# A change to a kernel

A Trainium2 kernel in raw Bass. Each change is traced through the code before it is run; then its result is given, and at the end why.

## The inputs

From the reference program:

~~~python
kernel_name = 'mk_gnn_resnorm_d1_gnn_r64_c692fb'
_drawn_inputs = setup_inputs
def setup_inputs(seed: int=0):
    np.random.seed(seed)
    _w = jnp.asarray
    def _rec_inputs():
        import jax
        import jax.numpy as jnp
        _gk = jax.random.key(seed)
        x = -0.000202 + 1 * jax.random.normal(jax.random.fold_in(_gk, 1), (50000, 64), jnp.float32)
        src = jax.random.randint(jax.random.fold_in(_gk, 2), (25000,), 0, 50000, jnp.int32)
        dst = jnp.minimum((50000 * jax.random.uniform(jax.random.fold_in(_gk, 3), (25000,)) ** 2.0).astype(jnp.int32), 49999)
        _o = jnp.argsort(dst, stable=True)
        src = src[_o]
        dst = dst[_o]
        edge_attr_64 = -6.74381e-05 + 0.999835 * jax.random.normal(jax.random.fold_in(_gk, 12), (25000, 64), jnp.float32)
        edge_type_10 = jax.random.randint(jax.random.fold_in(_gk, 13), (25000,), 0, 10, jnp.int32)
        return (x, src, dst, edge_attr_64, edge_type_10)
    x, src, dst, edge_attr_64, edge_type_10 = _rec_inputs()
    def _L0_gnn_setup():
        import jax, jax.numpy as jnp
        import numpy as np
        NEG_SLOPE = 0.01
        N_NODES = 100000
        N_EDGES = 1250000
        N_REL = 10
        D = 64
        key = jax.random.key(seed)
        ks = jax.random.split(key, 8)
        return {'nfeat': jax.random.normal(ks[0], (N_NODES, D), dtype=jnp.float32), 'efeat': jax.random.normal(ks[1], (N_EDGES, D), dtype=jnp.float32), 'relation_weight': jax.random.normal(ks[2], (N_REL, D, D), dtype=jnp.float32) * (1.0 / np.sqrt(D)), 'res_fc_w': jax.random.normal(ks[3], (D, D), dtype=jnp.float32) * (1.0 / np.sqrt(D)), 'res_fc2_w': jax.random.normal(ks[4], (D, D), dtype=jnp.float32) * (1.0 / np.sqrt(D)), 'src': jax.random.randint(ks[5], (N_EDGES,), 0, N_NODES, dtype=jnp.int32), 'dst': jnp.sort(jax.random.randint(ks[6], (N_EDGES,), 0, N_NODES, dtype=jnp.int32)), 'etype': jax.random.randint(ks[7], (N_EDGES,), 0, N_REL, dtype=jnp.int32)}
    _L0_gnn_all = _L0_gnn_setup()
    _L0_gnn_in = {k: v for k, v in _L0_gnn_all.items() if k in ('relation_weight', 'res_fc_w', 'res_fc2_w')}
    del _L0_gnn_all
    return {'x': x, 'src': src, 'dst': dst, 'edge_attr_64': edge_attr_64, 'edge_type_10': edge_type_10, 'L0_gnn_relation_weight': _L0_gnn_in['relation_weight'], 'L0_gnn_res_fc_w': _L0_gnn_in['res_fc_w'], 'L0_gnn_res_fc2_w': _L0_gnn_in['res_fc2_w']}
def setup_inputs(seed=0):
    import zlib
    import numpy as np
    out = dict(_drawn_inputs(seed))
    spreads = {}
    factors = {}
    for name, (base, spread) in spreads.items():
        noise = np.random.default_rng([zlib.crc32(name.encode()), seed]).standard_normal(out[name].shape)
        drawn = base * np.exp(spread * noise) if base else spread * noise
        out[name] = jnp.asarray(drawn.astype(out[name].dtype))
    for name, factor in factors.items():
        out[name] = (out[name] * factor).astype(out[name].dtype)
    return out
~~~

## The kernel

This version passes the check below. Parts that the changes do not touch are left out, as marked.

~~~python
from contextlib import ExitStack
import concourse.bass as bass
from concourse import mybir
ALU = mybir.AluOpType
ACT = mybir.ActivationFunctionType
AX = mybir.AxisListType
F32 = mybir.dt.float32
I32 = mybir.dt.int32
U8 = mybir.dt.uint8
P = 128
DMA = 16
COLS = 8
QUAD = 4
# ... lines 14 to 18 left out
RX = 13
RT = 2
RM = 4
RE = 3
RS = 4
RI = 4
# ... lines 25 to 28 left out
def wait(eng, sem, value):
    if value > 0:
        eng.wait_ge(sem, value)
def gnn_resnorm(nc, x, src, dst, eattr, etype, relw, resw, resw2, out):
    N, D = x.shape
    E = src.shape[0]
    R = relw.shape[0]
    T = -(-E // P)
    NS = -(-T // COLS)
# ... lines 38 to 45 left out
    def cols(s):
        return min(COLS, T - s * COLS)
    def groups(s):
        return cols(s) // QUAD
    G_BEFORE = [0]
    for s in range(NS):
        G_BEFORE.append(G_BEFORE[-1] + groups(s))
    Q_BEFORE = [2 * n for n in G_BEFORE]
    C_BEFORE = [QUAD * n for n in G_BEFORE]
    def tiles(s):
        return [d for d in range(3 * s + 3, 3 * s + 6) if 0 <= d < ND]
    LAST = NS + 3
    TR_DENSE, TR_PAIR, tr_uses = {}, {}, 0
    for s in range(-1, LAST + 1):
        for d in tiles(s)[0:1]:
            TR_DENSE[d], tr_uses = tr_uses, tr_uses + 1
        if 0 <= s - 2 < NS:
            for g in range(groups(s - 2)):
# ... lines 64 to 69 stand in the diff
    def columns(s):
        return [(j, side) for side in range(2) for j in range(cols(s)) if not (s in ROW_BLOCKS and (j, side) == (cols(s) - 1, 1))]
    E_NEED, e_count = [], [0] * RE
    for s in range(NS):
        e_count[s % RE] += (3 if s * COLS < LASTC else 2) * DMA
        E_NEED.append(e_count[s % RE])
    hist = nc.dram_tensor("hist", [P * T, D], F32).ap()
    typ_d = nc.dram_tensor("typ_d", [T, P], F32).ap()
    with ExitStack() as ctx:
        def sb(name, shape, dt=F32):
            return ctx.enter_context(nc.sbuf_tensor(name, shape, dt))
        def ps(name, shape):
            return ctx.enter_context(nc.psum_tensor(name, shape, F32))
        def sem(name):
            return ctx.enter_context(nc.semaphore(name))
        def sems(name, n):
            return [sem(f"{name}{i}") for i in range(n)]
        ident = sb("ident", [P, P])
        before = sb("before", [P, P])
        ones2 = sb("ones2", [P, 2])
        eps_t = sb("eps_t", [P, 1])
        w_rel = sb("w_rel", [P, R, D])
# ... lines 92 to 94 left out
        ends_i = sb("ends_i", [P, 2, T], I32)
        next_i = sb("next_i", [P, 2], I32)
        type_i = sb("type_i", [P, T], I32)
        type_f = sb("type_f", [P, T])
        type_T = sb("type_T", [P, 2, P])
        dst_f0 = sb("dst_f0", [P, T + 1])
        dst_f = sb("dst_f", [P, T + 1])
        same = sb("same", [P, T])
        start = sb("start", [P, T])
        row_i = sb("row_i", [P, T], I32)
        inf_f = sb("inf_f", [P, T + 1])
        sel = sb("sel", [P, T])
        scr = sb("scr", [P, T])
        m_all = sb("m_all", [P, T + 1])
        s_all = sb("s_all", [P, T + 1])
# ... lines 110 to 119 stand in the diff
        prod = sb("prod", [P, 512])
        wx = sb("wx", [P, COLS, D])
        delta = sb("delta", [P, 2, 2, COLS])
        wd = sb("wd", [P, 2, 2, COLS])
        rs = sb("rs", [P, 2, COLS])
        x_in = sb("x_in", [P, RI, 512])
        dT = sb("dT", [P, 2, 512])
        rd = sb("rd", [P, 2, 512])
        sqd = sb("sqd", [P, 2, 512])
        zd = sb("zd", [P, RZ, 512])
        zsd = sb("zsd", [P, DR])
        o_t = sb("o_t", [P, RO, 512])
        ssq = sb("ssq", [P, 2, 4, COLS])
# ... lines 133 to 148 left out
        xT_ps = ps("xT_ps", [P, COLS * P])
        t_ps = ps("t_ps", [P, 512])
        h_ps = ps("h_ps", [P, 512])
        tr_ps = ps("tr_ps", [P, 512])
        y_ps = ps("y_ps", [P, 1024])
        s_ps = ps("s_ps", [P, 512])
        YQ = 256
        consts, ident_done, before_done, pbase_done = sem("consts"), sem("ident_done"), sem("before_done"), sem("pbase_done")
        src_in, dst_in, far_set, type_in, next_in, w_in = sem("src_in"), sem("dst_in"), sem("far_set"), sem("type_in"), sem("next_in"), sem("w_in")
        next_set, resT, typeT_done, typeT_out, typ_saved = (
            sem("next_set"), sem("resT"), sem("typeT_done"), sem("typeT_out"), sem("typ_saved"))
        dst_cast, dst_masked, last_done, setup_w, setup_t, setup_d, setup_m = (
            sem("dst_cast"), sem("dst_masked"), sem("last_done"), sem("setup_w"), sem("setup_t"), sem("setup_d"), sem("setup_m"))
# ... lines 162 to 167 stand in the diff
        hist_stored = sems("hist_stored", RS)
        o_stored = sems("o_stored", RO)
        scattered = sems("scattered", RW)
        xT_done, masked, quad_done, eadd_done = sem("xT_done"), sem("masked"), sem("quad_done"), sem("eadd_done")
        tanh_done, prod_done, att_done, max_done = sem("tanh_done"), sem("prod_done"), sem("att_done"), sem("max_done")
        sub_done, delta_done, exp_done, wx_done = sem("sub_done"), sem("delta_done"), sem("exp_done"), sem("wx_done")
        chain_done, den_done, frec_done = sem("chain_done"), sem("den_done"), sem("frec_done")
        tr_in, tr_out, y_done, relu_done = sem("tr_in"), sem("tr_out"), sem("y_done"), sem("relu_done")
        zadd_done, zsum_done, zmid_done, dsq_done, dred_done = (
            sem("zadd_done"), sem("zsum_done"), sem("zmid_done"), sem("dsq_done"), sem("dred_done"))
        sqrt_done, rec_done, dmul_done = sem("sqrt_done"), sem("rec_done"), sem("dmul_done")
        h_done, uw_done, y12_done, pf_done = sem("h_done"), sem("uw_done"), sem("y12_done"), sem("pf_done")
        l_done, z1_done, z2_done, fsum_done, fsub_done = sem("l_done"), sem("z1_done"), sem("z2_done"), sem("fsum_done"), sem("fsub_done")
        fsq_done, red2_done, fmul_done, xfix_done = sem("fsq_done"), sem("red2_done"), sem("fmul_done"), sem("xfix_done")
        fx_pe, fx_v, fx_act, end_in, fix_out = sem("fx_pe"), sem("fx_v"), sem("fx_act"), sem("end_in"), sem("fix_out")
# ... lines 183 to 193 left out
        def pe_marks():
# ... lines 195 to 198 left out
            for s in range(-1, LAST + 1):
                main, e, f, d = 0 <= s < NS, s - 1, s - 2, tiles(s)
# ... lines 201 to 207 left out
                def quads(first, last):
                    if main:
                        for r in range(first, last):
                            mark(quad_done, s * R + r + 1, 16)
# ... lines 212 to 215 left out
                if main:
                    mark(eadd_done, s + 1, 2 * cols(s))
                if 0 <= e < NS:
                    mark(att_done, e + 1, 2 * cols(e))
# ... lines 220 to 239 left out
                if 0 <= s + 1 < NS:
                    mark(xT_done, s + 2, 2 * cols(s + 1))
# ... lines 242 to 245 left out
        def _(sp):
            def table(dram, tile, done):
                rows = dram[0:(P - 1) * T].rearrange("(p c) -> p c", c=T)
                sp.dma_start(tile[0:A0, 0:T], rows[0:A0, :]).then_inc(done, DMA)
                sp.dma_start(tile[A0:P - 1, 0:T], rows[A0:P - 1, :]).then_inc(done, DMA)
                sp.dma_start(tile[P - 1:P, 0:LASTC], dram[(P - 1) * T:E].rearrange("(a c) -> a c", a=1)).then_inc(done, DMA)
                sp.dma_start(tile[P - 1:P, LASTC:T], dram[0:T - LASTC].rearrange("(a c) -> a c", a=1)).then_inc(done, DMA)
            table(src, ends_i[:, 0, :], src_in)
            table(dst, ends_i[:, 1, :], dst_in)
            def load_x(d):
                if not 0 <= d < ND:
                    return
                if d >= RI:
                    sp.wait_ge(tr_in, TR_DENSE[d - RI] + 1)
                for a, b in x_parts(d):
                    sp.dma_start(x_in[a:b, d % RI, :], x[d * DB + a * DR:d * DB + b * DR, :].rearrange("(p j) f -> p (j f)", j=DR)
                                 ).then_inc(x_loaded[d % RI], DMA)
            def store_o(d):
                sp.wait_ge(dmul_done, d + 1)
                for a, b in x_parts(d):
                    sp.dma_start(out[d * DB + a * DR:d * DB + b * DR, :].rearrange("(p j) f -> p (j f)", j=DR), o_t[a:b, d % RO, :]
                                 ).then_inc(o_stored[d % RO], DMA)
            load_x(0)
            for n, w in enumerate([resw, resw, resw2]):
                sp.dma_start(res_rows[:, n * D:(n + 1) * D], w[:, :]).then_inc(w_in, DMA)
            table(etype, type_i[:, :], type_in)
            for h in range(2):
                sp.dma_start(w_rel[h * D:(h + 1) * D, :, :], relw.rearrange("r i o -> i r o")).then_inc(w_in, DMA)
            heads = dst[T:(P - 1) * T].rearrange("(p c) -> p c", c=T)
            sp.wait_ge(next_set, 1)
            sp.dma_start(next_i[0:P - 2, :], heads[:, 0:2]).then_inc(next_in, DMA)
            sp.dma_start(next_i[P - 2:P - 1, :], dst[(P - 1) * T:(P - 1) * T + 2].rearrange("(a c) -> a c", a=1)).then_inc(next_in, DMA)
# ... lines 278 to 284 stand in the diff
                             ).then_inc(typ_in[s % RT], DMA)
            edge_rows = eattr[0:(P - 1) * T, :].rearrange("(p c) f -> p c f", c=T)
            edge_last = eattr[(P - 1) * T:E, :].rearrange("(a c) f -> a c f", a=1)
            def load_e(s):
                if not 0 <= s < NS:
                    return
                wait(sp, eadd_done, s - RE + 1)
                c0, n = s * COLS, cols(s)
                n2 = min(n, LASTC - c0)
                done = e_in[s % RE]
                sp.dma_start(ea[0:A0, s % RE, 0:n, :], edge_rows[0:A0, c0:c0 + n, :]).then_inc(done, DMA)
                sp.dma_start(ea[A0:P - 1, s % RE, 0:n, :], edge_rows[A0:P - 1, c0:c0 + n, :]).then_inc(done, DMA)
                if n2 > 0:
                    sp.dma_start(ea[P - 1:P, s % RE, 0:n2, :], edge_last[:, c0:c0 + n2, :]).then_inc(done, DMA)
            def store_hist(e):
                sp.wait_ge(chain_done, C_BEFORE[e + 1])
                sp.dma_start(hist.rearrange("(p c) f -> p c f", c=T)[:, e * COLS:e * COLS + cols(e), :],
                             es[:, e % RS, 0:cols(e), :]).then_inc(hist_stored[e % RS], DMA)
            x_bytes = x.rearrange("n f -> (n f)").bitcast(U8)
            ROW = D * 4
# ... lines 305 to 313 stand in the diff
                    return
                s, j = ROW_BLOCKS[k], cols(ROW_BLOCKS[k]) - 1
                if part == 0:
                    sp.wait_ge(at_done, 1)
# ... lines 318 to 324 stand in the diff
                                 x_bytes[bass.DynSlice(at, ROW)].rearrange("(a c) -> a c", a=1)).then_inc(rows_in[k], DMA)
            load_x(1)
            load_x(2)
            load_e(0)
            sp.wait_ge(typeT_out, 2)
            sp.dma_start(typ_d[0:P, :], type_T[:, 0, :]).then_inc(typ_saved, DMA)
            sp.dma_start(typ_d[P:T, :], type_T[0:T - P, 1, :]).then_inc(typ_saved, DMA)
            sp.wait_ge(typ_saved, 2 * DMA)
            load_typ(0)
            load_x(3)
            load_e(1)
            for k in range(len(ROW_BLOCKS)):
                load_ids(k)
# ... lines 338 to 357 left out
        def _(pool):
# ... lines 359 to 366 left out
            (marks, ends), at = pe_marks(), [-1]
            def pace(n, scattered_blocks):
                step_end = ends[min(NS - 1, RW + 4 + scattered_blocks)]
                need = [k for k, (_, _, work) in enumerate(marks) if work <= min(n * PACE - LEAD if n < G_MOVES[NS] else n * PACE_OUT - LEAD_OUT, step_end)]
                if need and need[-1] > at[0]:
                    at[0] = need[-1]
                    pool.wait_ge(marks[at[0]][0], marks[at[0]][1])
            def gather(s):
                wait(pool, z2_done, s - RX + 1)
# ... lines 376 to 387 left out
            pool.affine_select(dst_f[:, :], dst_f[:, :], [[-1, T + 1]], ALU.is_ge, float(FAR),
# ... lines 389 to 395 left out
            def scatter(s):
                pool.wait_ge(fmul_done, s + 1)
                for j in range(cols(s)):
# ... lines 399 to 418 left out
            for k in range(RW):
                pool.wait_ge(scattered[k], sum(cols(s) for s in range(k, NS, RW)) * DMA)
            pool.wait_ge(fix_out, DMA)
        @block.tensor
        def _(pe):
            pe.wait_ge(ident_done, 1)
            pe.wait_ge(w_in, 5 * DMA)
            pe.transpose(s_ps[:, 0:D], res_rows[:, 0:2 * D], ident[0:D, 0:D])
            pe.transpose(s_ps[:, D:2 * D], res_rows[:, D:3 * D], ident[0:D, 0:D]).then_inc(resT, 1)
            pe.wait_ge(setup_t, 2 if T % COLS else 1)
            pe.transpose(y_ps[:, 0:P], type_f[:, 0:P], ident[:, :])
            pe.transpose(y_ps[0:T - P, P:2 * P], type_f[:, P:T], ident[:, :]).then_inc(typeT_done, 1)
            pe.wait_ge(dst_cast, 2)
            pe.matmul(y_ps[:, 512:512 + P], dst_f0[:, T - 1:T].to_broadcast([P, P]), ident[:, :],
                      start=True, stop=True).then_inc(last_done, 1)
            pe.wait_ge(setup_w, 7)
            def turn_in(s):
# ... lines 436 to 442 stand in the diff
                    mm = pe.transpose(xT_ps[:, k * P:(k + 1) * P], xsd[:, s % RX, j, :, :].rearrange("p a f -> p (a f)"),
                                      ident[:, :])
                mm.then_inc(xT_done, 1)
            def scores(e):
                pe.wait_ge(prod_done, e + 1)
                wait(pe, delta_done, e)
                if e >= 2:
                    pe.wait_ge(pf_done, Q_BEFORE[e - 1])
                half = cols(e) // 2
                b = (e % 2) * COLS
                for i in range(half):
                    mm = pe.matmul(s_ps[:, b + 2 * i:b + 2 * i + 2], prod[:, i * P:(i + 1) * P], ones2[:, :],
                                   start=True, stop=True)
                mm.then_inc(att_done, 1)
            def add_edges(s):
                pe.wait_ge(e_in[s % RE], E_NEED[s])
                wait(pe, tanh_done, s)
                half = cols(s) // 2
                for i in range(half):
# ... lines 462 to 478 stand in the diff
                wait(pe, tr_out, TR_DENSE[d])
                for j in range(4):
                    mm = pe.transpose(tr_ps[:, j * P:(j + 1) * P], x_in[:, d % RI, j * P:(j + 1) * P], ident[:, :])
                mm.then_inc(tr_in, 1)
            def dense_y(d):
                pe.wait_ge(tr_out, TR_DENSE[d] + 1)
                wait(pe, zadd_done, d)
                for j in range(4):
                    mm = pe.matmul(y_ps[:, j * 2 * P:(j + 1) * 2 * P], dT[:, d % 2, j * P:(j + 1) * P],
                                   bd_cat.rearrange("p k f -> p (k f)"), start=True, stop=True)
                mm.then_inc(y_done, 1)
            def pair_turn(f, g):
                pe.wait_ge(uw_done, f + 1)
                wait(pe, tr_out, TR_PAIR[f, g])
                for j in range(QUAD):
                    mm = pe.transpose(tr_ps[:, j * P:(j + 1) * P], uw[:, g * QUAD + j, :, :].rearrange("p k f -> p (k f)"),
                                      ident[:, :])
                mm.then_inc(tr_in, 1)
            def pair_y(f, q):
                pe.wait_ge(tr_out, TR_PAIR[f, q // 2] + 1)
                wait(pe, pf_done, Q_BEFORE[f] + q)
                wait(pe, delta_done, min(f + 2, NS))
                for j in range(2):
                    k = (q % 2) * 2 + j
                    mm = pe.matmul(s_ps[:, YQ + j * P:YQ + (j + 1) * P], uwT[:, q // 2, k * P:(k + 1) * P], bd_both[:, :],
                                   start=True, stop=True)
# ... lines 505 to 510 stand in the diff
                quarters = 2 * groups(f) if 0 <= f < NS else 0
                if D0 is not None:
                    dense_turn(D0)
                if main:
                    add_edges(s)
                if 0 <= e < NS:
                    scores(e)
                if D0 is not None:
                    dense_y(D0)
                if main:
                    quad(s, 0)
                if main:
                    quad(s, 1)
                if main:
                    quad(s, 2)
                if main:
                    quad(s, 3)
                if quarters > 0:
                    pair_turn(f, 0)
                if main:
                    quad(s, 4)
                if quarters > 2:
                    pair_turn(f, 1)
                if main:
                    quad(s, 5)
# ... lines 536 to 538 left out
                    dense_turn(D1)
                if main:
                    quad(s, 6)
                if quarters > 1:
                    pair_y(f, 1)
                if D1 is not None:
                    dense_y(D1)
                if main:
                    quad(s, 7)
                if quarters > 2:
                    pair_y(f, 2)
                if D2 is not None:
                    dense_turn(D2)
                if main:
# ... lines 553 to 559 stand in the diff
                    pair_y(f, 3)
                if s == NS + 1:
                    pe.wait_ge(fx_v, 8)
                    pe.transpose(xT_ps[:, 512:512 + P], msk[:, :], ident[:, :]).then_inc(fx_pe, 1)
                    pe.wait_ge(fx_v, 9)
                    pe.wait_ge(chain_done, T)
                    pe.wait_ge(den_done, NS)
                    pe.matmul(xT_ps[:, 0:D], off[:, :], es[:, (NS - 1) % RS, cols(NS - 1) - 1, :], start=True, stop=True)
                    pe.matmul(xT_ps[:, D:D + 1], off[:, :], s_all[:, T:T + 1], start=True, stop=True).then_inc(fx_pe, 1)
                if D2 is not None:
                    dense_y(D2)
                if s == NS + 2:
                    pe.wait_ge(fx_v, 15)
                    pe.transpose(xT_ps[:, 512:512 + P], before[:, :], ident[:, :]).then_inc(fx_pe, 1)
                    pe.wait_ge(fx_act, 3)
                    pe.matmul(xT_ps[:, 0:P], msk[:, :], bd_both[:, :], start=True, stop=True).then_inc(fx_pe, 1)
                if main:
                    quad(s, 9)
                if 0 <= s + 1 < NS:
                    turn_in(s + 1)
        @block.scalar
        def _(act):
            def tanh(e):
                n = cols(e) // 2 * P
# ... lines 584 to 589 stand in the diff
                act.copy(dT[:, d % 2, :], tr_ps[:, :]).then_inc(tr_out, 1)
            def dense_relu(d):
                act.wait_ge(y_done, d + 1)
                wait(act, zadd_done, d - 1)
                act.activation(rd[:, d % 2, :].rearrange("p (j f) -> p j f", j=4),
                               y_ps.rearrange("p (j k f) -> p j k f", j=4, k=2)[:, :, 0, :], ACT.Relu,
                               scale=1.0 - SLOPE).then_inc(relu_done, 1)
            def dense_square(d):
                act.wait_ge(zmid_done, d + 1)
                wait(act, dred_done, d - 1)
                act.activation(sqd[:, d % 2, :], zd[:, d % RZ, :], ACT.Square).then_inc(dsq_done, 1)
            def dense_norm(d):
                s = d // 3
                act.wait_ge(rec_done, s + 1)
                wait(act, o_stored[d % RO], d // RO * DMA)
# ... lines 605 to 608 left out
            def weights(e):
                act.wait_ge(delta_done, e + 1)
                wait(act, den_done, e - 1)
                act.activation(wd[:, e % 2, :, 0:cols(e)], delta[:, e % 2, :, 0:cols(e)], ACT.Exp).then_inc(exp_done, 1)
            def weigh(e, g):
                act.wait_ge(exp_done, e + 1)
                wait(act, chain_done, C_BEFORE[e])
# ... lines 616 to 618 left out
            def heads(f, g):
                act.wait_ge(frec_done, f + 1)
                wait(act, uw_done, f)
# ... lines 622 to 624 left out
            def pair_copy(f, g):
# ... lines 626 to 628 left out
                act.copy(uwT[:, g, :], tr_ps[:, :]).then_inc(tr_out, 1)
            def pair_out(f, q):
                act.wait_ge(y12_done, Q_BEFORE[f] + q + 1)
                wait(act, z1_done, f)
                act.copy(l12[:, 2 * q:2 * q + 2, :, :],
                         s_ps[:, YQ:YQ + 2 * P].rearrange("p (j k f) -> p j k f", j=2, k=2)).then_inc(pf_done, 1)
            def roots(s):
                wait(act, dred_done, min(ND, 3 * s + 3))
                wait(act, red2_done, min(NS, s - 3))
                wait(act, rec_done, s - 1)
                act.activation(sd[:, s % 2, :, :], ssq[:, s % 2, :, :], ACT.Sqrt, scale=1.0 / D, bias=eps_t[:, 0:1]).then_inc(sqrt_done, 1)
                act.activation(fix[:, 15:16], eps_t[:, 0:1], ACT.Exp)
            def final_square(f):
                act.wait_ge(fsub_done, f + 1)
                wait(act, red2_done, f)
                act.activation(sqf[:, 0:cols(f), :], zcf[:, f % 2, 0:cols(f), :], ACT.Square).then_inc(fsq_done, 1)
            def final_out(f, s):
                act.wait_ge(rec_done, s + 1)
                if f >= RW:
                    act.wait_ge(scattered[f % RW], sum(cols(n) for n in range(f % RW, f, RW)) * DMA)
                for j in range(cols(f)):
                    ins = act.activation(out_r[:, f % RW, j, :], zcf[:, f % 2, j, :], ACT.Copy, scale=rstd[:, s % 2, 3, j:j + 1])
                ins.then_inc(fmul_done, 1)
            act.wait_ge(setup_m, 2)
            for s in range(-1, LAST + 1):
                e, f, l, o = s - 1, s - 2, s - 3, s - 4
                D0, D1, D2 = (n if n in tiles(s) else None for n in (3 * s + 3, 3 * s + 4, 3 * s + 5))
                DP = 3 * s + 2 if 3 * s + 2 in tiles(s - 1) else None
                quarters, done = 2 * groups(f) if 0 <= f < NS else 0, tiles(s - 1)
                if 0 <= e < NS:
                    tanh(e)
# ... lines 660 to 665 stand in the diff
                    for g in range(groups(f)):
                        heads(f, g)
                for n in tiles(s - 2)[2:3]:
                    dense_norm(n)
                if D0 is not None:
                    dense_relu(D0)
                if 0 <= e < NS:
                    weights(e)
                    weigh(e, 0)
                if DP is not None:
                    dense_square(DP)
                if 0 <= o - 1 < NS and s <= NS:
                    final_out(o - 1, s - 1)
                if quarters > 0:
                    pair_copy(f, 0)
                if 0 <= e < NS and groups(e) > 1:
                    weigh(e, 1)
                if quarters > 2:
                    pair_copy(f, 1)
                if s >= 0:
                    roots(s)
                if quarters > 0:
# ... lines 688 to 714 left out
                if s == NS + 2:
                    act.wait_ge(fx_pe, 4)
                    act.copy(msk[:, :], xT_ps[:, 512:512 + P]).then_inc(fx_act, 1)
                    act.wait_ge(fx_pe, 5)
                    act.copy(off[:, :], xT_ps[:, 0:P]).then_inc(fx_act, 1)
# ... lines 720 to 729 left out
        def _(v):
# ... lines 731 to 743 left out
            v.memset(inf_f[:, T:T + 1], 0.0)
            v.wait_ge(setup_m, 1)
            v.memset(ones2[0:D, 0:1], 1.0)
            v.memset(ones2[D:P, 1:2], 1.0).then_inc(setup_m, 1)
            v.wait_ge(type_in, 4 * DMA)
            for c0, s_n, half in [(0, T // COLS, COLS // 2), (T // COLS * COLS, 1, T % COLS // 2)]:
                if half:
                    c1 = c0 + s_n * 2 * half
                    v.tensor_copy(type_f[:, c0:c1].rearrange("p (s h i) -> p s i h", h=2, i=half),
                                  type_i[:, c0:c1].rearrange("p (s i h) -> p s i h", h=2, i=half)).then_inc(setup_t, 1)
            v.wait_ge(resT, 1)
            v.wait_ge(setup_w, 2)
            for h in range(2):
# ... lines 757 to 762 stand in the diff
            v.tensor_copy(type_T[:, 0, :], y_ps[:, 0:P]).then_inc(typeT_out, 1)
            v.tensor_copy(type_T[0:T - P, 1, :], y_ps[0:T - P, P:2 * P]).then_inc(typeT_out, 1)
            v.wait_ge(dst_in, 4 * DMA)
            v.wait_ge(next_in, 2 * DMA)
            v.tensor_copy(dst_f0[:, 0:T], ends_i[:, 1, :]).then_inc(dst_cast, 1)
            v.tensor_copy(dst_f0[:, T:T + 1], next_i[:, 0:1]).then_inc(dst_cast, 1)
            def masks_of_ends():
                v.wait_ge(last_done, 1)
                v.wait_ge(before_done, 1)
                v.wait_ge(dst_cast, 2)
                v.scalar_tensor_tensor(msk[:, :], y_ps[:, 512:512 + P], dst_f0[:, 0:1], before[:, :], ALU.is_equal, ALU.mult).then_inc(setup_m, 1)
                v.wait_ge(setup_m, 3)
                v.tensor_scalar(off[:, :], msk[:, :], -1.0, NONE, ALU.add, ALU.mult).then_inc(setup_m, 1)
            def tables():
# ... lines 777 to 782 left out
                v.tensor_scalar(start[:, 1:T], same[:, 0:T - 1], -1.0, BIG, ALU.add, ALU.mult).then_inc(setup_d, 1)
            def rows():
                v.wait_ge(setup_d, 2)
                v.tensor_tensor(scr[:, :], same[:, :], inf_f[:, 0:T], ALU.add).then_inc(setup_d, 1)
                v.tensor_tensor(sel[:, :], inf_f[:, 0:T], same[:, :], ALU.mult).then_inc(setup_d, 1)
                v.wait_ge(setup_d, 5)
                v.scalar_tensor_tensor(row_i[:, :], scr[:, :], float(FAR), dst_f[:, 0:T], ALU.mult, ALU.add)
                v.tensor_reduce(fix[:, 0:1], sel[:, :], AX.X, ALU.add)
                v.tensor_reduce(fix[:, 1:2], inf_f[:, 0:T], AX.X, ALU.add).then_inc(setup_d, 1)
                v.wait_ge(setup_d, 6)
                v.tensor_tensor(fix[:, 2:3], fix[:, 0:1], fix[:, 1:2], ALU.subtract).then_inc(setup_d, 1)
                v.tensor_tensor(sel[:, :], inf_f[:, 0:T], inf_f[:, 1:T + 1], ALU.subtract)
                v.wait_ge(pbase_done, 1)
                v.tensor_tensor(fix_i[:, 0:1], fix[:, 1:2], pbase[:, :], ALU.add)
                v.wait_ge(setup_d, 7)
                v.tensor_scalar(fix[:, 3:4], fix[:, 2:3], 1.0, float(FAR), ALU.add, ALU.mult).then_inc(setup_d, 1)
                v.wait_ge(setup_d, 8)
                v.tensor_tensor(fix_i[:, 1:2], fix[:, 3:4], dst_f[:, 0:1], ALU.add).then_inc(setup_d, 1)
# ... lines 801 to 810 stand in the diff
                v.wait_ge(tanh_done, e + 1)
                wait(v, att_done, e)
                v.tensor_tensor(prod[:, 0:n], t_ps[:, 0:n], g_t[:, 0:n], ALU.mult).then_inc(prod_done, 1)
            def score_max(e):
                c, n = e * COLS, cols(e)
                b = (e % 2) * COLS
                v.wait_ge(att_done, e + 1)
                if e == 0:
                    v.wait_ge(setup_d, 3)
                wait(v, max_done, e)
                v.tensor_tensor_scan(m_all[:, c + 1:c + 1 + n], start[:, c:c + n], s_ps[:, b:b + n],
                                     m_all[:, c:c + 1], ALU.add, ALU.max).then_inc(max_done, 1)
            def differences(e):
                c, n = e * COLS, cols(e)
                b = (e % 2) * COLS
                v.wait_ge(max_done, e + 1)
                wait(v, exp_done, e - 1)
                v.tensor_tensor(delta[:, e % 2, 1, 0:n], m_all[:, c:c + n], m_all[:, c + 1:c + 1 + n], ALU.subtract).then_inc(sub_done, 1)
                v.tensor_tensor(delta[:, e % 2, 0, 0:n], s_ps[:, b:b + n], m_all[:, c + 1:c + 1 + n], ALU.subtract)
            def restarts(e):
                c, n = e * COLS, cols(e)
                v.wait_ge(sub_done, e + 1)
                v.tensor_tensor(delta[:, e % 2, 1, 0:n], delta[:, e % 2, 1, 0:n], start[:, c:c + n], ALU.add).then_inc(delta_done, 1)
            def sum_one(e, j):
                if j >= cols(e):
# ... lines 836 to 838 left out
                wait(v, chain_done, c)
# ... lines 840 to 843 left out
                v.scalar_tensor_tensor(es[:, e % RS, j, :], old, wd[:, e % 2, 1, j:j + 1], wx[:, j, :],
                                       ALU.mult, ALU.add).then_inc(chain_done, 1)
            def sums(e):
                c, n = e * COLS, cols(e)
                v.wait_ge(exp_done, e + 1)
                wait(v, den_done, e)
                v.tensor_tensor_scan(s_all[:, c + 1:c + 1 + n], wd[:, e % 2, 1, 0:n], wd[:, e % 2, 0, 0:n],
                                     s_all[:, c:c + 1], ALU.mult, ALU.add).then_inc(den_done, 1)
            def inverse(e):
                c, n = e * COLS, cols(e)
# ... lines 854 to 857 left out
            def dense_add(d):
                v.wait_ge(relu_done, d + 1)
                wait(v, dmul_done, d - RZ + 1)
# ... lines 861 to 865 left out
            def dense_centre(d):
                v.wait_ge(zsum_done, d + 1)
                z = zd[:, d % RZ, :].rearrange("p (j f) -> p j f", f=D)
                v.scalar_tensor_tensor(z, zsd[:, :].unsqueeze(2).to_broadcast([P, DR, D]), -1.0 / D, z, ALU.mult, ALU.add).then_inc(zmid_done, 1)
            def dense_sum(d):
                v.wait_ge(dsq_done, d + 1)
                wait(v, sqrt_done, d // 3 - 1)
                v.tensor_reduce(ssq[:, d // 3 % 2, d % 3, :], sqd[:, d % 2, :].rearrange("p (j f) -> p j f", f=D), AX.X,
                                ALU.add).then_inc(dred_done, 1)
            def inverse_roots(s):
                v.wait_ge(sqrt_done, s + 1)
                wait(v, fmul_done, s - 5)
                wait(v, dmul_done, min(ND, 3 * (s - 1)))
                v.reciprocal(rstd[:, s % 2, :, :], sd[:, s % 2, :, :]).then_inc(rec_done, 1)
            def pair(f):
                n = cols(f)
# ... lines 882 to 886 left out
                v.tensor_tensor(uw[:, 0:n, 1, :], h_t[:, 0:n, :], xd, ALU.mult).then_inc(uw_done, 1)
            def leaky(f):
                n = cols(f)
                v.wait_ge(pf_done, Q_BEFORE[f + 1])
                l = l12[:, 0:n, :, :].rearrange("p j k f -> p (j k f)")
                v.scalar_tensor_tensor(l, l, SLOPE, l, ALU.mult, ALU.max).then_inc(l_done, 1)
            def final_add(f):
                n = cols(f)
                v.wait_ge(l_done, f + 1)
                v.tensor_tensor(zf[:, 0:n, :], l12[:, 0:n, 0, :], l12[:, 0:n, 1, :], ALU.add).then_inc(z1_done, 1)
            def final_add_x(f):
                n = cols(f)
                v.wait_ge(z1_done, f + 1)
                v.tensor_tensor(zf[:, 0:n, :], zf[:, 0:n, :], xsd[:, f % RX, 0:n, 1, :], ALU.add).then_inc(z2_done, 1)
            def final_sum(f):
                n = cols(f)
                v.wait_ge(z2_done, f + 1)
                v.tensor_reduce(zs[:, 0:n], zf[:, 0:n, :], AX.X, ALU.add).then_inc(fsum_done, 1)
            def final_centre(f):
                n = cols(f)
                v.wait_ge(fsum_done, f + 1)
                wait(v, fmul_done, f - 1)
                v.scalar_tensor_tensor(zcf[:, f % 2, 0:n, :], zs[:, 0:n].unsqueeze(2).to_broadcast([P, n, D]), -1.0 / D,
                                       zf[:, 0:n, :], ALU.mult, ALU.add).then_inc(fsub_done, 1)
            def final_squares(f):
                n = cols(f)
                v.wait_ge(fsq_done, f + 1)
                wait(v, sqrt_done, f + 3)
                v.tensor_reduce(ssq[:, f % 2, 3, 0:n], sqf[:, 0:n, :], AX.X, ALU.add).then_inc(red2_done, 1)
            masks_of_ends()
            for s in range(-1, LAST + 1):
                main, e, f, l = 0 <= s < NS, s - 1, s - 2, s - 3
# ... lines 919 to 925 left out
                if main:
                    mask(s, 0)
                if main:
                    mask(s, 1)
                if on:
                    score_max(e)
                if main:
                    mask(s, 2)
                if on:
                    differences(e)
                if main:
                    mask(s, 3)
                if on:
                    restarts(e)
                if ending:
                    pair(f)
                if DP is not None:
# ... lines 943 to 950 stand in the diff
                    dense_add(D0)
                if on:
# ... lines 953 to 959 stand in the diff
                if D0 is not None:
                    dense_total(D0)
# ... lines 962 to 975 stand in the diff
                    final_centre(l)
                if on:
# ... lines 978 to 984 stand in the diff
                    dense_total(D1)
                if D1 is not None:
                    dense_centre(D1)
                if late:
                    final_squares(l)
                if on:
# ... lines 991 to 997 stand in the diff
                    inverse(e)
                if ending:
                    leaky(f)
                    final_add(f)
                if main:
                    product(s)
                if ending:
                    final_add_x(f)
                if D0 is not None:
                    dense_sum(D0)
                if s == NS:
                    v.wait_ge(max_done, NS)
                    v.tensor_tensor(scr[:, :], sel[:, :], m_all[:, 1:T + 1], ALU.mult).then_inc(fx_v, 1)
# ... lines 1011 to 1013 left out
                    v.tensor_tensor(before[:, :], xT_ps[:, 0:P], msk[:, :], ALU.mult).then_inc(fx_v, 1)
# ... lines 1015 to 1021 left out
                    v.tensor_scalar(fix[:, 5:6], fix[:, 4:5], -1.0, None, ALU.mult).then_inc(fx_v, 1)
                if D1 is not None:
                    dense_sum(D1)
                if s == NS + 1:
                    v.wait_ge(fx_act, 2)
                    v.tensor_tensor(msk[:, :], before[:, :], msk[:, :], ALU.mult).then_inc(fx_v, 1)
                    v.wait_ge(fx_pe, 2)
                    v.tensor_copy(off[:, :], xT_ps[:, 512:512 + P]).then_inc(fx_v, 1)
                    v.tensor_tensor(scr[:, :], sel[:, :], s_all[:, 1:T + 1], ALU.mult).then_inc(fx_v, 1)
# ... lines 1031 to 1034 left out
                    v.scalar_tensor_tensor(fix[:, 8:9], fix[:, 7:8], fix[:, 6:7], xT_ps[:, D:D + 1], ALU.mult, ALU.add).then_inc(fx_v, 1)
# ... lines 1036 to 1038 left out
                    v.scalar_tensor_tensor(before[:, 0:D], es_end[:, :], fix[:, 6:7], xT_ps[:, 0:D], ALU.mult, ALU.add).then_inc(fx_v, 1)
                    v.wait_ge(fx_v, 13)
                    v.tensor_scalar(es_end[:, :], before[:, 0:D], fix[:, 9:10], None, ALU.mult).then_inc(fx_v, 1)
# ... lines 1042 to 1044 left out
                    v.tensor_tensor(before[:, D:2 * D], es_end[:, :], xfix[:, :], ALU.mult).then_inc(fx_v, 1)
                if s == NS + 2:
                    v.wait_ge(fx_act, 4)
                    v.scalar_tensor_tensor(off[:, :], off[:, :], SLOPE, off[:, :], ALU.mult, ALU.max).then_inc(fx_v, 1)
# ... lines 1049 to 1055 left out
                    v.scalar_tensor_tensor(before[:, D:2 * D], fix[:, 13:14].to_broadcast([P, D]), -1.0 / D, es_end[:, :],
                                           ALU.mult, ALU.add).then_inc(fx_v, 1)
                    v.wait_ge(fx_v, 20)
                    v.scalar_tensor_tensor(off[:, 0:D], before[:, D:2 * D], 1.0, before[:, D:2 * D], ALU.mult, ALU.mult,
# ... lines 1060 to 1065 left out
def kernel(**inputs):
# ... lines 1067 to 1071 left out
    for name in ["x", "src", "dst", "edge_attr_64", "edge_type_10", "L0_gnn_relation_weight", "L0_gnn_res_fc_w",
# ... lines 1073 to 1079 left out
~~~

## The check

Each version is built for the chip and then run in the instruction-level simulator with its race detector on. The run must end, and the outputs must be finite and agree with the reference within bounds. A version can fail by a data race, a semaphore race, a deadlock, NaN or inf, wrong values, a read of memory that it has not written, or a refusal by the build. The simulator fills memory that was never written with NaN and refuses most reads of bytes that still belong to an earlier tile.

## Change 1, to the kernel above

~~~diff
--- before.py
+++ after.py
@@ -64,6 +64,10 @@
                 TR_PAIR[s - 2, g], tr_uses = tr_uses, tr_uses + 1
         for d in tiles(s)[1:3]:
             TR_DENSE[d], tr_uses = tr_uses, tr_uses + 1
+    RB = R - 1
+    PLAIN_AT = 4
+    def quad_count(m):
+        return m // RB * R + m % RB + (2 if m % RB >= PLAIN_AT else 1)
     ROW_BLOCKS = list(range(5, 25, 3)) + [24]
     CHUNK = 8
     PER_STEP = 6
@@ -110,10 +114,11 @@
         pbase = sb("pbase", [P, 1])
         fix = sb("fix", [P, 16])
         fix_i = sb("fix_i", [P, 2], I32)
-        row_ids = sb("row_ids", [1, len(ROW_BLOCKS), P], I32)
+        row_ids = sb("row_ids", [len(ROW_BLOCKS), P], I32)
         xsd = sb("xsd", [P, RX, COLS, 2, D])
         typ = sb("typ", [P, RT, COLS * P])
         xm = sb("xm", [P, RM, COLS * P])
+        xc = sb("xc", [P, COLS * P])
         ea = sb("ea", [P, RE, COLS, D])
         es = sb("es", [P, RS, COLS, D])
         g_t = sb("g_t", [P, 512])
@@ -162,6 +167,7 @@
         gathered = sems("gathered", RX)
         rows_in, ids_in = sems("rows_in", len(ROW_BLOCKS)), sem("ids_in")
         at_done = sem("at_done")
+        plain_done, dif_done = sem("plain_done"), sem("dif_done")
         typ_in = sems("typ_in", RT)
         e_in = sems("e_in", RE)
         x_loaded = sems("x_loaded", RI)
@@ -278,7 +284,7 @@
             def load_typ(s):
                 if not 0 <= s < NS:
                     return
-                wait(sp, masked, (s - RT + 1) * R)
+                wait(sp, masked, (s - RT + 1) * RB)
                 n = cols(s) * P
                 sp.dma_start(typ[:, s % RT, 0:n],
                              typ_d.rearrange("c e -> (c e)")[s * COLS * P:s * COLS * P + n].partition_broadcast(P)
@@ -305,9 +311,9 @@
             def load_ids(k):
                 c = ROW_BLOCKS[k] * COLS + cols(ROW_BLOCKS[k]) - 1
                 every = dst[0:(P - 1) * T].rearrange("(p c) -> c p", c=T)
-                sp.dma_start(row_ids[0:1, k, 0:P - 1], every[c:c + 1, :], allow_slow_non_contiguous=True).then_inc(ids_in, DMA)
+                sp.dma_start(row_ids[k:k + 1, 0:P - 1], every[c:c + 1, :], allow_slow_non_contiguous=True).then_inc(ids_in, DMA)
                 last = (P - 1) * T + c if c < LASTC else c - LASTC
-                sp.dma_start(row_ids[0:1, k, P - 1:P], dst[last:last + 1].rearrange("(a c) -> a c", a=1)).then_inc(ids_in, DMA)
+                sp.dma_start(row_ids[k:k + 1, P - 1:P], dst[last:last + 1].rearrange("(a c) -> a c", a=1)).then_inc(ids_in, DMA)
             def rows_at(n):
                 k, part = divmod(n, P // CHUNK)
                 if not 0 <= n < len(ROW_BLOCKS) * (P // CHUNK):
@@ -318,7 +324,7 @@
                     wait(sp, z2_done, s - RX + 1)
                 p0 = part * CHUNK
                 ids = [sp.alloc_register(f"id{n}_{i}") for i in range(CHUNK)]
-                sp.load(ids, row_ids[0:1, k, p0:p0 + CHUNK])
+                sp.load(ids, row_ids[k:k + 1, p0:p0 + CHUNK])
                 for i in range(CHUNK):
                     at = sp.snap(ids[i], donate=True, min_val=0, max_val=(N - 1) * ROW)
                     sp.dma_start(xsd[p0 + i:p0 + i + 1, s % RX, j, 1, :].bitcast(U8),
@@ -436,7 +442,7 @@
                 pe.wait_ge(gathered[s % RX], sum(len(columns(n)) for n in range(s % RX, s + 1, RX)) * DMA)
                 if s in ROW_BLOCKS:
                     pe.wait_ge(rows_in[ROW_BLOCKS.index(s)], P * DMA)
-                wait(pe, masked, s * R)
+                wait(pe, masked, s * RB)
                 half = cols(s) // 2
                 for j in range(cols(s)):
                     k = j % 2 * half + j // 2
@@ -462,17 +468,23 @@
                     mm = pe.matmul(h_ps[:, i * P:(i + 1) * P], ea[:, s % RE, 2 * i:2 * i + 2, :].rearrange("p h f -> p (h f)"),
                                    ident[:, :], start=(i == 0), stop=False, skip_group_check=True)
                 mm.then_inc(eadd_done, 1)
-            def quad(s, r):
-                pe.wait_ge(masked, s * R + r + 1)
-                if r == 0:
+            def quad(s, at):
+                plain = at == PLAIN_AT
+                r = RB if plain else at - (at > PLAIN_AT)
+                if plain:
+                    pe.wait_ge(plain_done, s + 1)
+                else:
+                    pe.wait_ge(masked, s * RB + r + 1)
+                if at == 0:
                     wait(pe, prod_done, s)
-                b = (s * R + r) % RM
                 n = cols(s) // 2 * P
+                moving = xc[:, :] if plain else xm[:, (s * RB + r) % RM, :]
+                w = w_rel[:, r, :]
                 for h in range(2):
-                    pe.matmul(t_ps[h * D:(h + 1) * D, 0:n], w_rel[0:D, r, :], xm[0:D, b, h * n:(h + 1) * n],
-                              start=(r == 0), stop=(r == R - 1), skip_group_check=True)
-                    mm = pe.matmul(h_ps[(1 - h) * D:(2 - h) * D, 0:n], w_rel[D:P, r, :], xm[D:P, b, (1 - h) * n:(2 - h) * n],
-                                   start=False, stop=(r == R - 1), skip_group_check=True)
+                    pe.matmul(t_ps[h * D:(h + 1) * D, 0:n], w[0:D, :], moving[0:D, h * n:(h + 1) * n],
+                              start=(at == 0), stop=(at == R - 1), skip_group_check=True)
+                    mm = pe.matmul(h_ps[(1 - h) * D:(2 - h) * D, 0:n], w[D:P, :], moving[D:P, (1 - h) * n:(2 - h) * n],
+                                   start=False, stop=(at == R - 1), skip_group_check=True)
                 mm.then_inc(quad_done, 1)
             def dense_turn(d):
                 pe.wait_ge(x_loaded[d % RI], x_need(d))
@@ -505,6 +517,7 @@
                 mm.then_inc(y12_done, 1)
             pe.wait_ge(typeT_out, 2)
             pe.wait_ge(setup_m, 3)
+            pe.wait_ge(dif_done, 1)
             for s in range(-1, LAST + 1):
                 main, e, f = 0 <= s < NS, s - 1, s - 2
                 D0, D1, D2 = (n if n in tiles(s) else None for n in (3 * s + 3, 3 * s + 4, 3 * s + 5))
@@ -553,7 +566,7 @@
                     quad(s, 8)
                 if s == NS:
                     pe.wait_ge(max_done, NS)
-                    pe.wait_ge(masked, NS * R)
+                    pe.wait_ge(masked, NS * RB)
                     pe.matmul(xT_ps[:, 0:P], m_all[:, T:T + 1].to_broadcast([P, P]), ident[:, :],
                               start=True, stop=True).then_inc(fx_pe, 1)
                 if quarters > 3:
@@ -584,6 +597,11 @@
                 act.wait_ge(quad_done, (e + 1) * R)
                 wait(act, prod_done, e)
                 act.activation(g_t[:, 0:n], h_ps[:, 0:n], ACT.Tanh).then_inc(tanh_done, 1)
+            def plain(s):
+                n = cols(s) * P
+                act.wait_ge(xT_done, s + 1)
+                wait(act, quad_done, (s - 1) * R + PLAIN_AT + 1 if s > 0 else 0)
+                act.copy(xc[:, 0:n], xT_ps[:, 0:n]).then_inc(plain_done, 1)
             def dense_copy(d):
                 act.wait_ge(tr_in, TR_DENSE[d] + 1)
                 wait(act, zadd_done, d - 1)
@@ -660,6 +678,8 @@
                 if s == 0:
                     act.wait_ge(xT_done, 1)
                     act.copy(xfix[:, :], xsd[:, 0, 0, 1, :]).then_inc(xfix_done, 1)
+                if 0 <= s < NS:
+                    plain(s)
                 if D0 is not None:
                     dense_copy(D0)
                 if 0 <= f < NS:
@@ -757,6 +777,8 @@
                 q = slice(h * D, (h + 1) * D)
                 v.tensor_copy(bd_cat[q, 0, q], s_ps[q, 0:D]).then_inc(setup_w, 1)
                 v.tensor_copy(bd_both[q, q], s_ps[q, D:2 * D]).then_inc(setup_w, 1)
+            v.wait_ge(w_in, 5 * DMA)
+            v.tensor_tensor(w_rel[:, 0:RB, :], w_rel[:, 0:RB, :], w_rel[:, RB:R, :].to_broadcast([P, RB, D]), ALU.subtract).then_inc(dif_done, 1)
             v.wait_ge(setup_w, 6)
             v.scalar_tensor_tensor(bd_cat[:, 1, :], bd_cat[:, 0, :], SLOPE, ident[:, :], ALU.mult, ALU.add).then_inc(setup_w, 1)
             v.wait_ge(typeT_done, 1)
@@ -801,10 +823,11 @@
             def mask(s, r):
                 n = cols(s) * P
                 if r == 0:
-                    v.wait_ge(xT_done, s + 1)
+                    v.wait_ge(plain_done, s + 1)
                     v.wait_ge(typ_in[s % RT], turn(s, RT) * DMA)
-                wait(v, quad_done, s * R + r + 1 - RM)
-                v.scalar_tensor_tensor(xm[:, (s * R + r) % RM, 0:n], typ[:, s % RT, 0:n], float(r), xT_ps[:, 0:n],
+                m = s * RB + r
+                wait(v, quad_done, quad_count(m - RM) if m >= RM else 0)
+                v.scalar_tensor_tensor(xm[:, m % RM, 0:n], typ[:, s % RT, 0:n], float(r), xT_ps[:, 0:n],
                                        ALU.is_equal, ALU.mult).then_inc(masked, 1)
             def product(e):
                 n = cols(e) // 2 * P
@@ -943,8 +966,6 @@
                     dense_centre(DP)
                 if main:
                     mask(s, 4)
-                if main:
-                    mask(s, 5)
                 if DP is not None:
                     dense_sum(DP)
                 if D0 is not None:
@@ -953,7 +974,7 @@
                     sum_one(e, 0)
                     sum_one(e, 1)
                 if main:
-                    mask(s, 6)
+                    mask(s, 5)
                 if on:
                     sum_one(e, 2)
                     sum_one(e, 3)
@@ -962,14 +983,14 @@
                 if late:
                     final_sum(l)
                 if main:
-                    mask(s, 7)
+                    mask(s, 6)
                 if on:
                     sum_one(e, 4)
                     sum_one(e, 5)
                 if s >= 0:
                     inverse_roots(s)
                 if main:
-                    mask(s, 8)
+                    mask(s, 7)
                 if D0 is not None:
                     dense_centre(D0)
                 if late:
@@ -978,7 +999,7 @@
                     sum_one(e, 6)
                     sum_one(e, 7)
                 if main:
-                    mask(s, 9)
+                    mask(s, 8)
                 if D1 is not None:
                     dense_add(D1)
                 if D1 is not None:
@@ -991,7 +1012,7 @@
                     sums(e)
                 if s == 0:
                     v.wait_ge(ids_in, 2 * len(ROW_BLOCKS) * DMA)
-                    v.tensor_scalar(row_ids[:, :, :], row_ids[:, :, :], float(4 * D), None, ALU.mult).then_inc(at_done, 1)
+                    v.tensor_scalar(row_ids[:, :], row_ids[:, :], float(4 * D), None, ALU.mult).then_inc(at_done, 1)
                 if s == 2:
                     rows()
                 if on:
~~~

### Trace

1. The hunks, in order.
- Schedule: RB = R-1 = 9, PLAIN_AT = 4, `quad_count`.
- SBUF: `row_ids` goes from [1, 8, P] to [8, P]; new `xc` [P, 1024]. Semaphores `plain_done` and `dif_done` are new.
- SP: `load_typ` counts `masked` by RB; `load_ids` and `sp.load` index partition k.
- PE: `turn_in` waits `masked` at s*RB. `quad(s, at)` takes `xc` at position 4. PE waits `dif_done`. The end matmul waits NS*RB.
- ACT: `plain(s)` copies `xT_ps` (two banks) to `xc`, placed after `tanh(e)`.
- Vector: `w_rel[:, 0:RB]` has its last relation subtracted. `mask` waits `plain_done`. The calls become mask 0..8, and `row_ids` is scaled in 2-D.

2. Sizes. T = 196, NS = 25, cols(24) = 4, and ROW_BLOCKS = 5, 8, ..., 23, 24 (eight entries). `row_ids` falls from 4096 to 512 bytes per partition and `xc` adds 4096, so the net growth is 512 bytes. The total cannot be formed from the printed allocations. By a rough count of the printed names, two more semaphores stay under the 256 on the core, of which some are reserved.

3. Algebra. Types run over 0..9. For type r < 9 the masked term gives x(W_r - W_9) and the plain term xW_9, which sum to xW_r. For type 9 only xW_9 remains. All is fp32, so the added rounding is near 1e-7 relative. Padded edges give the same result as ten masks, since their types come from the same table.

4. The subtraction of weights. Are the bytes loaded, and is the old value protected? `w_in` receives three increments for the residual weights and two for `w_rel`; `v.wait_ge(w_in, 5 * DMA)` takes the full sum. In and out share one pattern [P, 9, D]; the broadcast operand is slice 9, disjoint from the output. Both SBUF inputs start at partition 0. The printed PE code reads `w_rel` only in `quad`, behind `pe.wait_ge(dif_done, 1)`. SP issues the `w_rel` loads before its `next_set` wait, so nothing circles.

5. Count mapping. Masked quads r = 0..3 sit at positions 0..3 and finish at counts 1..4. Position 4 is plain (count 5). Quads r = 4..8 sit at positions 5..9, counts 6..10. `quad_count(3)` = 4, `quad_count(4)` = 6, `quad_count(8)` = 10, `quad_count(9)` = 11. All agree with position plus one.

6. `xm` slots. mask(0,4) has m = 4, slot 0, and waits quad_count(0) = 1. mask(0,8) has m = 8, slot 0, and waits quad_count(4) = 6, the reader at position 5. mask(1,0) has m = 9, slot 1, and waits quad_count(5) = 7. The last, m = 224, slot 0, waits quad_count(220) with 220 = 24*9+4, giving 246. PE uses `(s * RB + r) % RM` and waits `masked` at s*RB + r + 1 = m + 1, so slot and producer match.

7. `xc`. The first write waits `xT_done` 1; at s = 12 it waits `xT_done` 13 and `quad_done` 11*10+5 = 115, the plain quad of block 11. The read waits `plain_done` s+1. In block 24 the copy writes 512 columns and the halves read 0:256 and 256:512. Nothing unwritten is read.

8. `xT_ps` has a new reader. Can ACT and Vector read the bank together, or PE overwrite it early? mask(s,0) waits `plain_done` s+1, so Vector reads after the ACT copy completes. plain(s+1) waits `xT_done` s+2, raised by a `turn_in` that waited `masked` (s+1)*9. turn_in(s+1) overwrites only after mask(s,8), which follows the copy through `plain_done`; PE has also waited `plain_done` in quad position 4. The matmul at s == NS waits `masked` 225, exactly the total. Dropping the direct `xT_done` wait on Vector is covered, since `plain_done` is raised after ACT met `xT_done`. The increments ride on the copy itself, which the Trainium skill gives as the completion signal.

9. Accumulation flags. `t_ps` starts at position 0 and stops at 9. `h_ps` starts in `add_edges`, and all its quads carry start=False. The plain quad in the middle has start=False, so it adds to the written columns. Overwriting `t_ps` still waits `prod_done` at position 0.

10. Could the ACT copy close a cycle? ACT step s runs tanh(s-1), which needs `quad_done` s*10, then plain(s), which needs turn_in(s) at the end of PE step s-1. That adds only `gathered`, `rows_in` and `masked` s*9; the last quad already needed those masks. Vector step s was already behind tanh(s-1) through product(s-1). At s = 0 the Vector needs ACT step -1 finished: printed relu, copy and square waits there depend on PE and Vector step -1 as far as shown. `plain` precedes `dense_copy(D0)`, so it does not wait for tile 3.

11. Does a gather need ACT work that now comes after `plain`? For k up to 20 the scatter of block k needs final_out(k) in ACT step k+5, which already stood behind weights(e), hence behind PE scores of the same step and behind turn_in. `dense_norm` of tile 3s-1 is newly behind turn_in(s). A cycle would need SP to store that tile before the row loads of block s. The SP loop is left out; PER_STEP = 6 chunks a step against 16 chunks per block about every three steps points to loads issued ahead. Nothing printed gives a cycle.

12. Vector against PE progress. mask(s,8) stands where mask(s,9) stood and waits count 6 of the block, as mask 9 did. mask(s,7) waits 4 where mask 8 waited 5. mask(s+1,0) waits 7, as before. Is quad position 4 starved? It needs only the early ACT copy. No wait became stricter between these two engines. The printed `pe_marks` names `quad_done` up to s*R+10, still reached with ten quads.

13. `typ` slots. load_typ(2) waits `masked` 1*9, meaning all nine masks of block 0; load_typ(24) waits 23*9 = 207. Both are reachable. A left-out line still waiting on `masked` in tens would hang, but none is printed.

14. `row_ids`. Each row k gets columns 0:127 and 127:128 by two DMAs, 16 increments of 16 in total, matching `2 * len(ROW_BLOCKS) * DMA`. The scaling covers 8 partitions from start 0, all written. The largest value, 49999*256 = 12.8 million, is below 2^24, so it is exact. `sp.load` reads eight contiguous words of partition k after `at_done`. The Trainium skill does not say that a register load must use partition 0.

15. New operands. The ACT copy reads 1024 fp32 of PSUM, within its 4K limit, and writes SBUF. Each matmul takes weights and moving data from the same partition half, and output columns stay at 512 or fewer, one bank.

16. Weighing. The riskiest new access is the ACT read of `xT_ps`, shared with Vector masks and PE transposes; `v.wait_ge(plain_done, s + 1)` together with `wait(pe, masked, s * RB)` closes it. What remains is 512 bytes of growth, a register load off partition 0 and left-out SP order. No fault follows from the printed lines, so the forecast is a pass.

Verdict before the run: it passes the check (chance of passing: 84 in 100).

### Result

The version passed the check. It also gave the right result on a Trainium2 chip.

## Why change 1 passed

A near version failed with a data race:

~~~text
PsumBankConflict: PSUM bank conflict (core 0): Activation READ(xT_ps) and the earlier DVE READ(xT_ps) both use PSUM bank 0, partitions 0-31, and nothing orders them: the earlier instruction is DVE instruction #44 and engine Activation is only synchronized with DVE instructions through #39.
[cut]
~~~

From that version to this one:

~~~diff
--- before.py
+++ after.py
@@ -444,5 +444,4 @@
                     pe.wait_ge(rows_in[ROW_BLOCKS.index(s)], P * DMA)
                 wait(pe, masked, s * RB)
-                wait(pe, plain_done, s)
                 half = cols(s) // 2
                 for j in range(cols(s)):
@@ -569,5 +568,4 @@
                     pe.wait_ge(max_done, NS)
                     pe.wait_ge(masked, NS * RB)
-                    pe.wait_ge(plain_done, NS)
                     pe.matmul(xT_ps[:, 0:P], m_all[:, T:T + 1].to_broadcast([P, P]), ident[:, :],
                               start=True, stop=True).then_inc(fx_pe, 1)
@@ -681,4 +679,6 @@
                     act.wait_ge(xT_done, 1)
                     act.copy(xfix[:, :], xsd[:, 0, 0, 1, :]).then_inc(xfix_done, 1)
+                if 0 <= s < NS:
+                    plain(s)
                 if D0 is not None:
                     dense_copy(D0)
@@ -690,6 +690,4 @@
                 if D0 is not None:
                     dense_relu(D0)
-                if 0 <= s < NS:
-                    plain(s)
                 if 0 <= e < NS:
                     weights(e)
@@ -826,5 +824,5 @@
                 n = cols(s) * P
                 if r == 0:
-                    v.wait_ge(xT_done, s + 1)
+                    v.wait_ge(plain_done, s + 1)
                     v.wait_ge(typ_in[s % RT], turn(s, RT) * DMA)
                 m = s * RB + r
~~~

The easiest place to break is the new second reader of `xT_ps`. `act.copy(xc[:, 0:n], xT_ps[:, 0:n])` on ACT and the `mask` reads on Vector touch the same banks and quadrants, and two reads count as a conflict; the Trainium skill's PSUM page and the message agree on this.

The near version let both engines start from the same transposes: `mask` waited `xT_done`, and ACT's `plain` waited `xT_done` too. Nothing ordered the copy against masks 0 to 4 of the same block; mask 8 was behind it, through the plain quad's place in its `quad_done` wait. The message shows this: an Activation read of `xT_ps` in bank 0 against the earlier DVE instruction #44, with ACT synchronized only through #39. The pair is likely `plain(0)` and an early mask.

The passing version makes mask 0 wait `plain_done` at `s + 1`, so Vector reads only after the copy completes. The next copy waits `xT_done`, whose `turn_in` waited `masked` at `s * RB`, so it follows all nine masks. Because Vector's masks now imply the copy, PE's two dropped `plain_done` waits are covered by `masked`. `plain(s)` also moved ahead of `dense_copy(D0)`, so the masks wait for less ACT work. Whether the old position would stall with the new wait is not run.

The trace in hindsight. The forecast was right. Step 8 decided it: it asked whether ACT and Vector could read the bank together and closed that with `plain_done` before mask 0 and `masked` before the next `turn_in`. One clause of step 11 is false for most steps: `dense_norm` of tile 3s-1 is not newly behind turn_in(s) while D0 exists, because ACT already ran `dense_copy(D0)` before it, and PE issues `dense_turn(D0)` after turn_in(s). This does not weaken the forecast, since the order it feared mostly stood before the change. The recounts hold: `quad_count(220)` is 246, the last `masked` total is 225, and the plain quad of block 11 is count 115. Step 2 rested on a rough count of names, step 11 on the left-out SP loop, and step 14 left the register load off partition 0 open. The simulator pass and the chip run settle these for this kernel: space sufficed, no cycle closed, and `sp.load` from rows 1 to 7 works.

To carry over. When a change gives a PSUM tensor a reader on a second engine, check that a wait orders it against every other engine's access to that bank and quadrant, reads included, both within a block and before the next overwrite.
